# A change to a kernel

A Trainium2 kernel in raw Bass. Each change is traced through the code before it is run; then its result is given, and at the end why.

## The inputs

The reference program's inputs, by name, type and shape:

~~~text
x: float32 [1250, 1024]
src: int32 [21250]
dst: int32 [21250]
edge_type_8: int32 [21250]
edge_weight: float32 [21250]
L0_gnn_wenc: float32 [500, 1024]
L0_gnn_benc: float32 [500]
L0_gnn_wdec: float32 [1024, 500]
L0_gnn_bdec: float32 [1024]
L0_gnn_conv_weight: float32 [500, 500]
L0_gnn_lin_weight: float32 [500, 500]
L0_ffn_w1: float32 [4, 1024, 512]
L0_ffn_b1: float32 [4, 512]
L0_ffn_w2: float32 [4, 512, 1024]
L0_ffn_b2: float32 [4, 1024]
L0_ffn_wr: float32 [1024, 4]
L0_ffn_br: float32 [4]
L1_gnn_weight: float32 [8, 1024, 1024]
L1_gnn_root: float32 [1024, 1024]
L1_gnn_bias: float32 [1024]
L1_gnn_w_gate: float32 [2048, 1024]
L1_gnn_b_gate: float32 [1024]
L1_ffn_gate_w: float32 [8, 1024]
L1_ffn_gate_b: float32 [8]
L1_ffn_expert_bias: float32 [8]
L1_ffn_w1: float32 [8, 1024, 512]
L1_ffn_b1: float32 [8, 512]
L1_ffn_w2: float32 [8, 512, 1024]
L1_ffn_b2: float32 [8, 1024]
~~~

## The kernel

This version passes the check below. Parts that the changes do not touch are left out, as marked.

~~~python
from contextlib import ExitStack
import concourse.bass as bass
import numpy as np
from concourse import mybir
F32 = mybir.dt.float32
F32R = mybir.dt.float32r
BF16 = mybir.dt.bfloat16
I32 = mybir.dt.int32
U32 = mybir.dt.uint32
ALU = mybir.AluOpType
ACT = mybir.ActivationFunctionType
AX = mybir.AxisListType
P = 128
N_NODES = 1250
D = 1024
NT = -(-N_NODES // P)
NPAD = NT * P
LAST = N_NODES - (NT - 1) * P
KD = D // P
HALF = 512
# ... lines 21 to 24 left out
N_EDGES = 21250
ET = -(-N_EDGES // P)
RING = 8
# ... lines 28 to 34 stand in the diff
KH = HID // P
E1 = 8
TSLOTS = -(-((N_NODES + E1 * (P - 1)) // P) // 2) * 2
# ... lines 38 to 42 left out
MOEG = [(7, 3), (0, 4), (4, 3)]
MOE_POS = [0, 3, 7]
SUMROW = LAST
# ... lines 46 to 48 left out
SPLIT_Y = 2 * E0 * len(MOEG)
SPLIT_ROOT = SPLIT_Y + 2 * REL
SPLIT_GATE = SPLIT_ROOT + 2
SPLIT_TOP = SPLIT_GATE + 2
# ... lines 53 to 62 left out
A_UP = A_LIN + NT
A_Y = A_UP + E0 * KH * len(MOEG)
V_PRE = 0
V_DEC = 1
V_ROUTE = V_DEC + 2 * NT
V_DOWN = V_ROUTE + len(TOKG) + 1
V_ROOT = V_DOWN + E0 * 2 * NT
V_GATE0 = V_ROOT + 2 * NT
V_GATE = V_GATE0 + 2 * NT
V_ROUTE2 = V_GATE + 2 * NT
V_PRE2 = V_ROUTE2 + len(TOKG) + 1
# ... lines 74 to 83 stand in the diff
        def sb(name, shape, dt=F32):
            return ctx.enter_context(nc.sbuf_tensor(name, shape, dt))
        def sem(name):
            return ctx.enter_context(nc.semaphore(name))
# ... lines 88 to 90 left out
        y_dram = dram("y_rows", (NPAD, REL, D))
        inv_dram = dram("inv_count", (NPAD, REL))
        x3_dram = dram("x3_rows", (NPAD, D))
        gate0_dram = dram("gate0_rows", (NPAD, D))
        xn_dram = dram("xn_rows", (NPAD, D))
# ... lines 96 to 102 stand in the diff
            at[region] = base
            base += 4 * n
        sb("arena", [P, sum(size.values())])
        def place(name, region, shape, dt=F32, skip=0):
            return nc.alloc_sbuf_tensor_at(name, shape, dt, offset=at[region] + 4 * skip)
        X = place("X", "x", [P, NT, D])
        XT = place("XT", "xt", [P, KD, NPAD])
        U = place("U", "u", [P, NT * D])
# ... lines 111 to 117 stand in the diff
        xl = place("xl", "u", [P, KD, NPAD], F32R)
        wh = place("wh", "w", [P, 8, HALF], F32R)
        wl = place("wl", "w", [P, 8, HALF], F32R, skip=8 * HALF)
        raw = place("raw", "room", [P, 8, HALF])
        score_rows = place("score_rows", "xn", [8, NPAD])
        score_rows2 = place("score_rows2", "u", [8, NPAD])
        hh = place("hh", "xn", [P, KH, HALF], F32R)
        hl = place("hl", "os", [P, KH, HALF], F32R)
# ... lines 126 to 132 stand in the diff
        gate0_tile = place("gate0_tile", "w", [P, 2, D], skip=6 * D)
        u_rows = X
        hT = U[:, 0:KE * NPAD].rearrange("p (c n) -> p c n", c=KE)
# ... lines 136 to 148 left out
        e_key = scratch(ET)
        e_hot = scratch(NT * ET)
        e_cum = scratch(NT * ET)
        e_pos = scratch(ET)
        e_lane = scratch(ET)
        e_slot = scratch(ET)
# ... lines 155 to 157 left out
        e_pack = e_key
        perm_lane = room[:, :, 0:P]
        perm_val = room[:, :, P:P + 2 * SLOTS]
        iota_free = sb("iota_free", [P, SLOTS])
        iota_part = sb("iota_part", [P, 1])
# ... lines 163 to 169 stand in the diff
        l_w = sb("l_w", [P, SLOTS])
        l_src = sb("l_src", [P, SLOTS], I32)
        l_row8 = sb("l_row8", [P, SLOTS], I32)
        l_rel = sb("l_rel", [P, SLOTS])
        l_row = sb("l_row", [P, SLOTS])
        l_tile = sb("l_tile", [P, SLOTS], I32)
        l_inv_at = sb("l_inv_at", [P, SLOTS], I32)
        l_inv = sb("l_inv", [P, SLOTS])
        l_tmp = sb("l_tmp", [P, SLOTS])
# ... lines 179 to 185 stand in the diff
        prei = sb("prei", [P, 2, NT], I32)
        stats = sb("stats", [P, 2, 2, 6])
        mv = sb("mv", [P, NT, 2])
        std = sb("std", [P, NT])
        rstd = sb("rstd", [P, NT])
        b_enc = sb("b_enc", [P, KE])
# ... lines 192 to 198 stand in the diff
        b_route = sb("b_route", [P, E0])
        w_route2 = sb("w_route2", [P, KD, E1])
        b_route2 = sb("b_route2", [P, 2, E1])
        logits = sb("logits", [P, NT, 8])
        top = sb("top", [P, NT, 8])
# ... lines 204 to 222 left out
        b_rgcn = XN[:, 1, :]
        b_gate = XN[:, 0, :]
# ... lines 225 to 239 left out
        tok_raw2 = [place("tok_raw2_0", "xt", [P, KH, HALF], skip=16 * HALF), place("tok_raw2_1", "xn", [P, KH, HALF])]
        last_rows = [W[:].rearrange("p b (c n) -> p (b c) n", n=D)[:, m, :] for m in range(8)] + [XN[:, m, :] for m in range(NT - 8)]
        moe_rows = XT[:].rearrange("p k n -> p (k n)").rearrange("p (m n) -> p m n", m=NT)
        pairs = [ctx.enter_context(nc.psum_tensor(f"pair{i}", [P, D], F32)) for i in range(4)]
        banks = [pairs[i // 2][:, (i % 2) * HALF:(i % 2 + 1) * HALF] for i in range(8)]
# ... lines 245 to 250 stand in the diff
        def sems(n, *names):
            return [[sem(f"{x}{i}") for i in range(n)] for x in names]
        edges_in, consts_in, bias_in, pad_zero = map(sem, ("edges_in", "consts_in", "bias_in", "pad_zero"))
        (x_in,) = sems(3, "x_in")
        w_in, tok_rows_in, tok_bias_in = sems(2, "w_in", "tok_rows_in", "tok_bias_in")
# ... lines 256 to 261 stand in the diff
        room_zero = sem("room_zero")
        iota_done, consts_ready = sem("iota_done"), sem("consts_ready")
        stats_ready, std_ready, xn_ready = sem("stats_ready"), sem("std_ready"), sem("xn_ready")
        t_full, t_read = sem("t_full"), sem("t_read")
        a_full, a_read = sem("a_full"), sem("a_read")
        v_full, v_read = sem("v_full"), sem("v_read")
# ... lines 268 to 271 left out
        at_ready, issued = sem("at_ready"), sem("issued")
        hot1_ready = sem("hot1_ready")
        hot_ready, slot_added = sem("hot_ready"), sem("slot_added")
        slot_summed = sem("slot_summed")
        inv_ready, inv_stored = sem("inv_ready"), sem("inv_stored")
        inv_in, inv_kept, inv_listed = sem("inv_in"), sem("inv_kept"), sem("inv_listed")
# ... lines 278 to 286 left out
        csum_ready = sem("csum_ready")
        tok_high_ready = sem("tok_high_ready")
# ... lines 289 to 295 stand in the diff
        uh_ready = sem("uh_ready")
        (tiles_in,) = sems(2, "tiles_in")
# ... lines 298 to 305 left out
        def os_uses(k, n):
            return (n - k + 3) // 4
        @block.sync
        def _(sp):
            for dst, src in ((e_dst, a["dst"]), (e_src, a["src"]), (e_typ, a["edge_type_8"]), (e_w, a["edge_weight"])):
                sp.dma_start(dst, src.rearrange("(p t) -> p t", t=ET)).then_inc(edges_in, 16)
            tiles = a["x"][0:(NT - 1) * P, :].rearrange("(m p) d -> p m d", p=P)
            for i in range(2):
                lo, hi = (0, 4) if i == 0 else (4, NT - 1)
# ... lines 315 to 319 left out
            def wide(ap):
                return ap.rearrange("(k p) n -> p k n", p=P)
# ... lines 322 to 344 left out
            with sp.Fori(0, E0) as e:
                for g in range(len(MOEG)):
                    i = len(MOEG) * e + g
                    sp.wait_ge(wl_ready, 16 * i + 1)
                    src = a["L0_ffn_w1"][bass.ds(e, 1), :, :].rearrange("e (k p) n -> p (e k) n", p=P)
                    sp.dma_start(raw[:], src).then_inc(raw_in, 16)
                    sp.wait_ge(wl_ready, 16 * i + 9)
                    for h in range(2):
                        src = a["L0_ffn_w2"][bass.ds(e, 1), :, h * HALF:(h + 1) * HALF].rearrange("e (k p) n -> p (e k) n", p=P)
                        sp.dma_start(raw[:, h * KH:(h + 1) * KH, :], src).then_inc(raw_in, 16)
            def relation(r, h):
                src = a["L1_gnn_weight"][bass.ds(r, 1), :, h * HALF:(h + 1) * HALF]
                sp.dma_start(raw[:], src.rearrange("r (k p) n -> p (r k) n", p=P)).then_inc(raw_in, 16)
            sp.wait_ge(wl_ready, 8 * SPLIT_Y + 1)
            relation(0, 0)
            sp.wait_ge(stats_ready, 3)
            sp.dma_start(x3_dram.rearrange("(m p) d -> p m d", p=P), X[:]).then_inc(x3_stored, 16)
            sp.wait_ge(wl_ready, 8 * SPLIT_Y + 9)
            relation(0, 1)
            with sp.Fori(1, REL) as r:
                for h in range(2):
                    sp.wait_ge(wl_ready, 16 * r + (8 * SPLIT_Y + 8 * h + 1))
                    relation(r, h)
            sp.wait_ge(t_read, T_LN3 + 2 * NT)
            sp.dma_start(b_rgcn, a["L1_gnn_bias"].partition_broadcast(P)).then_inc(bias_in, 16)
            sp.dma_start(b_gate, a["L1_gnn_b_gate"].partition_broadcast(P)).then_inc(bias_in, 16)
# ... lines 371 to 385 stand in the diff
                sp.dma_start(x3_tile[:, m % 2, :], x3_dram[m * P:(m + 1) * P, :]).then_inc(tiles_in[m % 2], 16)
                sp.dma_start(gate0_tile[:, m % 2, :], gate0_dram[m * P:(m + 1) * P, :]).then_inc(tiles_in[m % 2], 16)
            def weights(new, loads, arrived):
                sp.sem_inc(sp_turn, 1)
                with sp.If(new != 0):
                    for dst, src in loads:
                        sp.dma_start(dst, src).then_inc(arrived, 16)
                with sp.Else():
                    sp.sem_inc(arrived, 16 * len(loads))
# ... lines 395 to 414 left out
        def _(pool):
# ... lines 416 to 430 left out
            pool.memset(room[:], 0.0).then_inc(room_zero, 1)
            pool.wait_ge(list_zero, 16)
            pool.wait_ge(scatter_ready, 1)
            for n, t in enumerate(range(ET - SCATTERED, ET)):
                if n:
# ... lines 436 to 455 stand in the diff
            for s in range(SLOTS):
                if s >= RING0:
                    pool.wait_ge(slot_summed, s + 1)
                pool.indirect_dma_start(rows_h2[:, s % RING0, :], None, h2_dram,
                                        bass.IndirectOffsetOnAxis(ap=l_src[:, s:s + 1], axis=0)
                                        ).then_inc(rows_in[s % RING0], 16)
            pool.wait_ge(inv_stored, 16)
            pool.wait_ge(a_full, A_Y + 1)
            inv_rows = inv_dram.rearrange("n (r o) -> (n r) o", o=1)
            with pool.Fori(0, SLOTS // RING) as i:
                pool.tensor_copy(at_ring[:, 0, :], l_inv_at[:, bass.ds(RING * i, RING)]).then_inc(at_ready, 1)
                pool.wait_ge(at_ready, i + 1)
                pool.sem_inc(issued, 1)
                for k in range(RING):
                    pool.indirect_dma_start(inv_ring[:, k:k + 1], None, inv_rows,
                                            bass.IndirectOffsetOnAxis(ap=at_ring[:, 0, k:k + 1], axis=0)
                                            ).then_inc(inv_in, 16)
                pool.wait_ge(inv_in, 16 * RING * (i + 1))
                pool.sem_inc(issued, 1)
                pool.tensor_copy(l_inv[:, bass.ds(RING * i, RING)], inv_ring[:, :]).then_inc(inv_kept, 1)
# ... lines 476 to 488 stand in the diff
                    pool.sem_inc(issued, 1)
                    pool.tensor_copy(at_ring[:, 0, b:b + 1], tok_list[:, bass.ds(2 * i + b, 1)]).then_inc(at_ready, 1)
                    pool.wait_ge(at_ready, rounds + 2 * i + b + 1)
                    pool.sem_inc(issued, 1)
# ... lines 493 to 496 left out
            for k in range(4):
                pool.wait_ge(os_out[k], 16 * os_uses(k, total))
# ... lines 499 to 503 left out
        def _(pe):
            mm = nc.tensor.matmul
# ... lines 506 to 517 left out
            def transpose_x(base):
                for m in range(NT):
                    pe.wait_ge(xn_ready, (base_ln[base]) * NT + m + 1)
                    row = last_rows[m] if base == T_LN4 else XN[:, m % 2, :]
# ... lines 522 to 609 left out
            def expert(e, sum_constants=False):
                for g, (m0, tiles) in enumerate(MOEG):
# ... lines 612 to 644 left out
                    if g == 0 and sum_constants:
                        pe.wait_ge(v_read, 2 * NT * e + V_DOWN + 2 * tiles)
                        for h in range(2):
                            cols = slice(h * HALF, (h + 1) * HALF)
# ... lines 649 to 656 left out
            def split_unit(u, bank, full, read, base):
                for m in range(NT):
                    cols = slice(m * P, (m + 1) * P)
                    pe.wait_ge(read, base + (m - 1))
                    for k in range(KD):
                        if m == 0:
                            pe.wait_ge(wl_ready, 8 * u + (k + 2))
                        o = bank[m % 2]
                        mm(o, xh[:, k, cols], wh[:, k, :], start=(k == 0), stop=False)
                        mm(o, xl[:, k, cols], wh[:, k, :], start=False, stop=False)
                        last = mm(o, xh[:, k, cols], wl[:, k, :], start=False, stop=(k == KD - 1))
                        if m == NT - 1 and k < KD - 1:
                            last.then_inc(w_free, 1)
                    last.then_inc(full, 1)
# ... lines 671 to 693 stand in the diff
                    transpose4(T_U + 2 * m + j, [u_rows[:, m, (4 * j + q) * P:(4 * j + q + 1) * P] for q in range(4)])
            transpose_u(0)
            for m in range(NT):
# ... lines 697 to 699 left out
                for h in range(2):
                    q = V_GATE + 2 * m + h
                    pe.wait_ge(v_read, q - 1)
                    for k in range(KD):
                        if m == 0:
                            pe.wait_ge(gate_l_ready, 8 * h + k + 1)
# ... lines 706 to 773 left out
        def _(act):
            def copy(dst, src, func=ACT.Copy, **kw):
                return nc.scalar.activation(dst, src, func, **kw)
# ... lines 777 to 854 left out
            def split_h(u, full, group):
                act.wait_ge(raw_in, 16 * u + (RAW_Y + 16))
                for k in range(KD):
                    if k < KD - 1:
                        act.wait_ge(w_free, 7 * u + (FREE_Y - 7 + k + 1))
                    else:
                        act.wait_ge(full, group)
                    piece_h(k)
            with act.Fori(0, REL) as r:
                for h in range(2):
                    for m in range(NT):
# ... lines 866 to 870 left out
                        act.wait_ge(os_out[k], 16 * (2 * NT // 4) * r + 16 * (n // 4))
                        act.wait_ge(a_full, 2 * NT * r + (A_Y + j + 1))
                        copy(OS[:, k, :], a_bank[(A_Y + j) % 2][:]).then_inc(a_read, 1)
# ... lines 874 to 894 stand in the diff
                    act.wait_ge(t_full, q + 1)
# ... lines 896 to 903 stand in the diff
            roots(4)
            for m in range(NT):
                act.wait_ge(xn_ready, 3 * NT + m + 1)
# ... lines 907 to 912 left out
            def take(n, parity, dst, func=ACT.Copy):
                act.wait_ge(t_full, n + (T_SLOT + 1))
                copy(dst, tok_bank[parity][:].rearrange("p (q n) -> p q n", q=4), func).then_inc(tok_high_ready, 1)
# ... lines 916 to 934 left out
            def tok_slot_step(i, b, final=False):
                s = 2 * i + b
                if not final:
                    at = slot_new[0:1, s + 1:s + 2] if isinstance(i, int) else slot_new[0:1, bass.ds(s + 1, 1)]
# ... lines 939 to 964 left out
        def _(dve):
            v = nc.vector
            steps = [0]
            def link(ins):
                steps[0] += 1
                ins.then_inc(dve_step, 1)
                dve.wait_ge(dve_step, steps[0])
# ... lines 972 to 984 left out
            def normalise(n, base, kept=False, split=False):
                dve.wait_ge(std_ready, n)
                link(v.reciprocal(rstd[:], std[:]))
                for m in range(NT):
                    if m >= 2 and not kept:
                        dve.wait_ge(t_full, base + 2 * m - 2)
                    row = last_rows[m] if kept else XN[:, m % 2, :]
                    v.tensor_scalar(row, X[:, m, :], mv[:, m, 0:1], rstd[:, m:m + 1],
                                    ALU.subtract, ALU.mult).then_inc(xn_ready, 1)
# ... lines 994 to 996 left out
                    x_low(NT - 1, base)
            def keep_scores(q, n, rows):
# ... lines 999 to 1005 stand in the diff
                link(last)
                link(v.tensor_tensor_scan(cum, onehot, onehot, 0.0, ALU.add, ALU.max))
                ends = cum.rearrange("p (g t) -> p g t", t=cols)[:, :, cols - 1]
                v.memset(pre[:, 2, 0:1], 0.0)
                v.tensor_copy(pre[:, 2, 1:groups], ends[:, 0:groups - 1])
                link(v.tensor_copy(pre[:, 0, gs], ends))
# ... lines 1012 to 1020 stand in the diff
                v.sem_inc(v_read, 1)
                link(v.scalar_tensor_tensor(pre[:, 3, gs], pre[:, 7, gs], 1.0, pre[:, 2, gs], ALU.subtract, ALU.subtract))
                for g in range(groups):
                    part = slice(g * cols, (g + 1) * cols)
                    last = v.scalar_tensor_tensor(onehot[:, part], cum[:, part], pre[:, 3, g:g + 1], onehot[:, part], ALU.add, ALU.mult)
                v.scalar_tensor_tensor(tmp, key, float(groups), far, ALU.is_ge, ALU.mult)
                link(last)
                link(v.tensor_reduce(pos, onehot.rearrange("p (g t) -> p t g", t=cols), AX.X, ALU.add))
                link(v.tensor_tensor(pos, pos, tmp, ALU.add))
# ... lines 1030 to 1044 left out
            v.tensor_scalar(pad_mask[:, 1:2], pad_mask[:, 0:1], -1.0, 1.0, ALU.mult, ALU.add).then_inc(consts_ready, 1)
# ... lines 1046 to 1050 left out
            def first_ln():
                for m in range(NT):
                    if m in (0, 4, NT - 1):
                        dve.wait_ge(x_in[(0, 4, NT - 1).index(m)], 16)
# ... lines 1055 to 1061 stand in the diff
            link(v.tensor_copy(e_lane, e_dst))
            link(v.tensor_scalar(e_dst, e_t0, 7, None, ALU.arith_shift_right))
            link(v.tensor_copy(e_slot, e_dst))
            link(v.scalar_tensor_tensor(e_pack, e_src, float(REL), e_typ, ALU.mult, ALU.add))
# ... lines 1066 to 1072 left out
            v.sem_inc(scatter_ready, 1)
            dve.wait_ge(list_zero, 16)
            def permute(t, k, first=False):
                if not first:
                    dve.wait_ge(perm_done, t - 3)
                col = (lambda ap: ap[:, t:t + 1]) if isinstance(t, int) else (lambda ap: ap[:, bass.ds(t, 1)])
# ... lines 1079 to 1098 left out
            def make_hots(lo):
                col = lambda ap: ap[:, lo:lo + BATCH]
                ks = slice(lo % RING, lo % RING + BATCH)
                def wide(ap, n):
                    return ap.unsqueeze(2).broadcast_to([P, BATCH, n])
# ... lines 1104 to 1106 left out
                v.tensor_tensor(hot1[:, ks, :], iota(P), wide(col(l_row), P), ALU.is_equal).then_inc(hot1_ready, 1)
            tile_regs = [dve.alloc_register(f"tile{k}") for k in range(BATCH)]
            def add_slots(lo):
                regs = [tile_regs[s % BATCH] for s in range(lo, lo + BATCH)]
                dve.reg_load(regs, l_tile[0:1, lo:lo + BATCH])
                tiles = [dve.snap(r, min_val=0, max_val=NT - 1) for r in regs]
                for s, t in zip(range(lo, lo + BATCH), tiles):
                    dve.wait_ge(slot_summed, RING0 + s + 1)
                    if s > 0:
# ... lines 1116 to 1124 stand in the diff
                make_hots(lo)
            v.memset(agg, 0.0).then_inc(agg_zero, 1)
            dve.wait_ge(agg_zero, 1)
            for lo in range(0, SLOTS, BATCH):
                if lo in LIN_AT:
                    m = LIN_AT.index(lo)
                    dve.wait_ge(slot_added, lo)
                    dve.wait_ge(a_full, A_LIN + m + 1)
                    v.tensor_tensor(agg[:, m, :], a_bank[(A_LIN + m) % 2][:], agg[:, m, :], ALU.add).then_inc(a_read, 1)
                    dve.wait_ge(a_read, A_LIN + m + 1)
# ... lines 1135 to 1137 left out
            dve.wait_ge(slot_added, SLOTS)
# ... lines 1139 to 1145 left out
            for m in range(NT):
                for h in range(2):
                    q = V_DEC + 2 * m + h
                    cols = slice(h * HALF, (h + 1) * HALF)
# ... lines 1150 to 1192 left out
            def expert(e, final=False):
# ... lines 1194 to 1201 left out
                for g, (m0, tiles) in enumerate(MOEG):
                    i = len(MOEG) * e + g
                    sum_group = m0 + tiles == NT
                    for c in range(KH):
# ... lines 1206 to 1210 left out
                        high = hh[:, c, 0:tiles * P]
                        dve.wait_ge(a_read, KH * i + (A_UP + c + 1))
                        if sum_group:
                            col = (NT - 1 - m0) * P + SUMROW
# ... lines 1215 to 1222 left out
                    for m in range(m0, m0 + tiles):
                        for h in range(2):
                            j = 2 * (MOE_POS[g] + m - m0) + h
                            cols = slice(h * HALF, (h + 1) * HALF)
# ... lines 1227 to 1239 left out
                    if final and g > 0:
                        dve.wait_ge(v_read, 2 * NT * e + V_DOWN + 2 * (MOE_POS[g] + tiles))
# ... lines 1242 to 1248 left out
            def split_l(u):
                for k in range(KD):
                    piece_l(u, k)
# ... lines 1252 to 1301 stand in the diff
                    u_low(m + 1)
                dve.wait_ge(tiles_in[b], 32 * (m // 2) + 32)
                link(v.tensor_scalar(xn_tile[:, b, :], x3_tile[:, b, :], mv[:, m, 0:1], rstd[:, m:m + 1], ALU.subtract, ALU.mult))
                dve.wait_ge(tanh_ready, m + 1)
                link(v.tensor_tensor(mixed[:, b, :], mixed[:, b, :], xn_tile[:, b, :], ALU.subtract))
                for h in range(2):
                    q = V_GATE + 2 * m + h
                    cols = slice(h * HALF, (h + 1) * HALF)
                    dve.wait_ge(v_full, q + 1)
                    v.tensor_tensor(gate0_tile[:, b, cols], gate0_tile[:, b, cols], v_bank[q % 2][:], ALU.add).then_inc(v_read, 1)
                dve.wait_ge(v_read, V_GATE + 2 * m + 2)
# ... lines 1313 to 1453 left out
~~~

## The check

Each version is built for the chip and then run in the instruction-level simulator with its race detector on. The run must end, and the outputs must be finite and agree with the reference within bounds. A version can fail by a data race, a semaphore race, a deadlock, NaN or inf, wrong values, a read of memory that it has not written, or a refusal by the build. The simulator fills memory that was never written with NaN and refuses most reads of bytes that still belong to an earlier tile. The race detector takes semaphore waits and drains, with what follows from them, as order. Queue order serves between TensorE's matmuls and transposes, except in the row-tile case below; on another engine it does not order a compute instruction's write after an earlier compute instruction's read, whatever the distance. It also counts as data races, when nothing orders them, two engines on one PSUM bank and 32-partition quadrant, reads included; two matmuls from different row tiles of one tiling mode into one bank and quadrant; and two Pool instructions in which different Q7 cores both read or both write the same 16 partitions, the cores being counted from each operand's start partition. A wait on an engine's compute instruction covers its earlier compute instructions. Most reads of SBUF or PSUM bytes last written under another tensor's name are refused, padding included.

## Change 1, to the kernel above

~~~diff
--- before.py
+++ after.py
@@ -28,7 +28,12 @@
 RING0 = 16
 BATCH = 4
 SCATTERED = 47
-SLOTS = -(-((N_EDGES + NT * (P - 1)) // P) // RING) * RING
+PAIRS = (N_EDGES + NT * (2 * P - 1)) // (2 * P)
+SLOTS = 2 * PAIRS
+RING1 = 5
+CHANGE, END = 8, 16
+UNIT_SLOTS = 4 * (NT - 1) + CHANGE
+assert SLOTS % RING == 0 and 4 * UNIT_SLOTS + END - CHANGE == SLOTS
 REL = 8
 E0 = 4
 HID = 512
@@ -74,10 +79,13 @@
 V_LIST2 = V_PRE2 + 1
 V_SLOT = V_LIST2 + 1
 O_Y = NT
-O_GATE0 = O_Y + 2 * NT * REL
-O_MOE = O_GATE0 + 2 * NT
+O_MOE = O_Y + 2 * NT * REL
 RAW_Y = 16 * 3 * E0 * len(MOEG)
 FREE_Y = 13 * E0 * len(MOEG)
+def halved(s):
+    return s % 6 != 5
+def halved_before(s):
+    return s - s // 6
 def build(nc, a, out):
     ctx = ExitStack()
     with ctx:
@@ -96,7 +104,7 @@
         moe_dram = dram("moe_rows", (TSLOTS * P, D))
         list_rows = (P - 1) * SLOTS + (int(NOWHERE) >> 7) + ET
         list_dram = dram("list_rows", (list_rows + 1, 2))
-        size = dict(x=NT * D, xt=NT * D, u=NT * D, w=8 * D, room=4 * D, xn=2 * D, os=4 * HALF)
+        size = dict(x=NT * D, xt=NT * D, u=NT * D, w=8 * D, room=4 * D, xn=2 * D, os=4 * HALF, b2=D, hot=RING * P, sel=P)
         base = -(-nc.sbuf_base // 32) * 32
         at = {}
         for region, n in size.items():
@@ -111,7 +119,6 @@
         W = place("W", "w", [P, 2, 8 * HALF])
         room = place("room", "room", [P, 4, D])
         rows_h2 = XT[:].rearrange("p k n -> p (k n)")[:, 0:RING0 * EMBP].rearrange("p (b n) -> p b n", n=EMBP)
-        rows_y = W[:].rearrange("p b (c n) -> p (b c) n", n=D)
         XN = place("XN", "xn", [P, 2, D])
         OS = place("OS", "os", [P, 4, HALF])
         xh = place("xh", "xt", [P, KD, NPAD], F32R)
@@ -126,7 +133,14 @@
         h_raw = place("h_raw", "os", [P, KH, HALF])
         gate_h = [place(f"gate_h{h}", r, [P, 8, HALF], F32R) for h, r in enumerate(("xt", "u"))]
         gate_l = [place(f"gate_l{h}", r, [P, 8, HALF], F32R, skip=8 * HALF) for h, r in enumerate(("xt", "u"))]
-        raw1 = [place(f"raw1_{h}", r, [P, 4, HALF], skip=16 * HALF) for h, r in enumerate(("xt", "u"))]
+        gate_raw = [place(f"gate_raw{h}", r, [P, 8, HALF], skip=8 * HALF) for h, r in enumerate(("xt", "u"))]
+        unit_raw = place("unit_raw", "w", [P, 8, HALF], skip=8 * HALF)
+        y_at = [("room", i * D) for i in range(4)] + [("xn", D)]
+        rows_y = [place(f"rows_y{i}", r, [P, D], skip=n) for i, (r, n) in enumerate(y_at)]
+        low_y = [place(f"low_y{i}", r, [P, D], F32R, skip=n) for i, (r, n) in enumerate(y_at)]
+        high_y = [place("high_y0", "b2", [P, D], F32R), place("high_y1", "os", [P, D], F32R, skip=2 * HALF)]
+        hot01 = place("hot01", "hot", [P, RING, P], F32R)
+        hot_inv = place("hot_inv", "sel", [P, P])
         uh = place("uh", "w", [P, 2, KD, P], F32R)
         ul = place("ul", "w", [P, 2, KD, P], F32R, skip=2 * D)
         x3_tile = place("x3_tile", "w", [P, 2, D], skip=4 * D)
@@ -163,7 +177,7 @@
         ident = sb("ident", [P, P])
         before = sb("before", [P, P])
         ones = sb("ones", [P, P])
-        sel_sum = sb("sel_sum", [P, P])
+        sel_sum = place("sel_sum", "sel", [P, P])
         pad_mask = sb("pad_mask", [P, 3])
         eps = sb("eps", [P, 1])
         l_pack = sb("l_pack", [P, SLOTS], I32)
@@ -179,7 +193,7 @@
         at_ring = sb("at_ring", [P, 2, RING], I32)
         inv_ring = sb("inv_ring", [P, RING])
         hot = XN[:, 0, :].rearrange("p (c n) -> p c n", n=P)
-        hot1 = sb("hot1", [P, RING, P], BF16)
+        hot1 = place("hot1", "hot", [P, RING, P], BF16)
         hotr = sb("hotr", [P, RING, REL], BF16)
         count = sb("count", [P, NT, REL])
         pre = sb("pre", [P, 8, NT])
@@ -192,7 +206,7 @@
         b_up = sb("b_up", [P, E0 * KH])
         g_up = sb("g_up", [P, E0 * KH])
         g_up2 = sb("g_up2", [P, E0 * KH])
-        b2_rows = sb("b2_rows", [E0, D])
+        b2_rows = place("b2_rows", "b2", [E0, D])
         w_route = sb("w_route", [P, KD, E0])
         route_h = sb("route_h", [P, KD, E0], F32R)
         route_l = sb("route_l", [P, KD, E0], F32R)
@@ -245,6 +259,7 @@
         a_bank, v_bank, t_bank = banks[0:2], banks[2:4], banks[4:6]
         sum_bank = [banks[2], banks[3], banks[6], banks[7]]
         list_bank = banks[6]
+        sum_pair = [pairs[0], pairs[2], pairs[3]]
         perm_iota = banks[7][:, 0:SLOTS]
         sum_iota = banks[4][:, 0:P]
         tok_bank = banks[4:7]
@@ -256,6 +271,11 @@
         xn_stored = sem("xn_stored")
         (os_out,) = sems(4, "os_out")
         (rows_in,) = sems(RING0, "rows_in")
+        (y_in,) = sems(RING1, "y_in")
+        (gate0_out,) = sems(2, "gate0_out")
+        unit_in, gate_in = sem("unit_in"), sem("gate_in")
+        u_init = sem("u_init")
+        high_ready, low_ready, hot_inv_ready = sem("high_ready"), sem("low_ready"), sem("hot_inv_ready")
         agg_zero = sem("agg_zero")
         list_zero, scatter_ready, scattered, list_in = map(sem, ("list_zero", "scatter_ready", "scattered", "list_in"))
         (moe_in,) = sems(NT, "moe_in")
@@ -289,7 +309,7 @@
         x3_stored = sem("x3_stored")
         route_parts_ready = sem("route_parts_ready")
         xh_ready = sem("xh_ready")
-        raw_in, raw1_in = sem("raw_in"), sem("raw1_in")
+        raw_in = sem("raw_in")
         w_free = sem("w_free")
         wh_ready, wl_ready = sem("wh_ready"), sem("wl_ready")
         gate_h_ready, gate_l_ready = sem("gate_h_ready"), sem("gate_l_ready")
@@ -371,15 +391,33 @@
             root = [a["L1_gnn_root"][:, h * HALF:(h + 1) * HALF] for h in range(2)]
             bottom = [a["L1_gnn_w_gate"][D:2 * D, h * HALF:(h + 1) * HALF] for h in range(2)]
             top = [a["L1_gnn_w_gate"][0:D, h * HALF:(h + 1) * HALF] for h in range(2)]
-            for u, src in zip(range(SPLIT_ROOT, SPLIT_TOP + 1), root + bottom + top):
-                sp.wait_ge(wl_ready, 8 * u + 1)
-                sp.dma_start(raw[:], wide(src)).then_inc(raw_in, 16)
+            sp.wait_ge(wl_ready, 8 * SPLIT_ROOT + 1)
+            sp.dma_start(raw[:], wide(root[0])).then_inc(raw_in, 16)
+            def next_unit(j, src):
+                sp.wait_ge(w_free, FREE_Y + 7 * (2 * REL + j) - 3)
+                sp.dma_start(unit_raw[:, 0:4, :], wide(src[0:4 * P, :])).then_inc(unit_in, 16)
+                sp.wait_ge(v_full, V_ROOT + j * NT)
+                sp.dma_start(unit_raw[:, 4:8, :], wide(src[4 * P:8 * P, :])).then_inc(unit_in, 16)
+            def gate0_out_tile(n):
+                h, m = divmod(n, NT)
+                sp.wait_ge(v_read, V_GATE0 + n + 1)
+                sp.dma_start(gate0_dram[m * P:(m + 1) * P, h * HALF:(h + 1) * HALF], OS[:, n % 2, :]).then_inc(gate0_out[n % 2], 16)
+            next_unit(1, root[1])
+            next_unit(2, bottom[0])
+            for n in range(NT - 2):
+                gate0_out_tile(n)
+            next_unit(3, bottom[1])
+            for n in range(NT - 2, 2 * NT - 2):
+                gate0_out_tile(n)
             sp.wait_ge(v_full, V_GATE)
-            for j in range(2):
-                sp.dma_start(raw1[j][:], wide(top[1][4 * j * P:4 * (j + 1) * P, :])).then_inc(raw1_in, 16)
-            sp.wait_ge(slot_summed, RING0 + 2 * SLOTS)
-            for k in range(4):
-                sp.wait_ge(os_out[k], 16 * os_uses(k, O_MOE))
+            for h in range(2):
+                for j in range(2):
+                    rows = slice(4 * j * P, 4 * (j + 1) * P)
+                    sp.dma_start(gate_raw[h][:, 4 * j:4 * j + 4, :], wide(top[h][rows, :])).then_inc(gate_in, 16)
+            for n in range(2 * NT - 2, 2 * NT):
+                gate0_out_tile(n)
+            for k in range(2):
+                sp.wait_ge(gate0_out[k], 16 * NT)
             for m in range(NT):
                 if m >= 2:
                     sp.wait_ge(mixed_ready, m - 1)
@@ -436,20 +474,6 @@
                     pool.wait_ge(perm_done, n * (PERMUTED - 8) // SCATTERED)
                 pool.indirect_dma_start(list_dram, bass.IndirectOffsetOnAxis(ap=e_at[:, t:t + 1], axis=0),
                                         e_rec[:, t, :], None).then_inc(scattered, 16)
-            def gather_slots(table, at_list, rows, done, rounds_done):
-                with pool.Fori(0, SLOTS // (2 * RING)) as i:
-                    for half in range(2):
-                        pool.tensor_copy(at_ring[:, half, :], at_list[:, bass.ds(2 * RING * i + half * RING, RING)]).then_inc(at_ready, 1)
-                        for k in range(RING):
-                            if k % BATCH == 0:
-                                pool.wait_ge(slot_summed, done + 2 * RING * i + half * RING + k + BATCH + RING0 - RING)
-                                pool.sem_inc(issued, 1)
-                            if k == 0:
-                                pool.wait_ge(at_ready, rounds_done + 2 * i + half + 1)
-                                pool.sem_inc(issued, 1)
-                            pool.indirect_dma_start(rows(k), None, table,
-                                                    bass.IndirectOffsetOnAxis(ap=at_ring[:, half, k:k + 1], axis=0)
-                                                    ).then_inc(rows_in[k], 16)
             pool.wait_ge(list_ready, 1)
             for k in range(4):
                 pool.wait_ge(os_out[k], 16 * os_uses(k, NT))
@@ -476,13 +500,25 @@
                 pool.wait_ge(inv_kept, i + 1)
                 pool.sem_inc(issued, 1)
             pool.sem_inc(inv_listed, 1)
+            pool.wait_ge(x3_stored, 16)
+            pool.wait_ge(xn_ready, 3 * NT)
+            pool.wait_ge(bias_in, 48)
+            for m in range(NT):
+                pool.tensor_copy(u_rows[:, m, :], b_rgcn).then_inc(u_init, 1)
+            pool.wait_ge(u_init, NT)
+            pool.wait_ge(wl_ready, 8 * SPLIT_ROOT + 9)
             for k in range(4):
-                pool.wait_ge(os_out[k], 16 * os_uses(k, O_GATE0))
-            pool.wait_ge(v_full, V_GATE)
-            gather_slots(y_dram.rearrange("n r d -> (n r) d"), l_row8, lambda k: rows_y[:, k, :], SLOTS, SLOTS // RING)
+                pool.wait_ge(os_out[k], 16 * os_uses(k, O_MOE))
+            y_rows = y_dram.rearrange("n r d -> (n r) d")
+            for s in range(SLOTS):
+                if s >= RING1:
+                    pool.wait_ge(slot_summed, RING0 + SLOTS + s - RING1 + 1)
+                pool.indirect_dma_start(rows_y[s % RING1][:], None, y_rows,
+                                        bass.IndirectOffsetOnAxis(ap=l_row8[:, s:s + 1], axis=0)
+                                        ).then_inc(y_in[s % RING1], 16)
             pool.wait_ge(tok_list_ready, 1)
             pool.wait_ge(xn_stored, 16 * NT)
-            rounds = 2 * SLOTS // RING
+            rounds = SLOTS // RING
             with pool.Fori(0, TSLOTS // 2) as i:
                 for b in range(2):
                     pool.wait_ge(t_full, T_SLOT + 3 * (2 * i + b) - 4)
@@ -671,23 +707,49 @@
             with pe.Fori(0, REL) as r:
                 for h in range(2):
                     split_unit(2 * r + (SPLIT_Y + h), [a_bank[(A_Y + j) % 2] for j in range(2)], a_full, a_read, 2 * NT * r + (A_Y + h * NT))
+            def sum_slot(s):
+                p = s // 2
+                if s % 2 == 0 and p >= 3:
+                    pe.wait_ge(slot_added, SLOTS + p - 2)
+                o = sum_pair[p % 3]
+                first, last = s % 2 == 0, s % 2 == 1
+                if halved(s):
+                    pe.wait_ge(hot1_ready, SLOTS // BATCH + s // BATCH + 1)
+                    pe.wait_ge(low_ready, halved_before(s) + 1)
+                    hot_s, high, low = hot01[:, s % RING, :], high_y[halved_before(s) % 2], low_y[s % RING1]
+                    for h in range(2):
+                        cols = slice(h * HALF, (h + 1) * HALF)
+                        mm(o[:, cols], hot_s, high[:, cols], start=first, stop=False)
+                    for h in range(2):
+                        cols = slice(h * HALF, (h + 1) * HALF)
+                        done = mm(o[:, cols], hot_s, low[:, cols], start=False, stop=last)
+                else:
+                    pe.wait_ge(hot_inv_ready, s // 6 + 1)
+                    pe.wait_ge(y_in[s % RING1], 16 * (s // RING1 + 1))
+                    for h in range(2):
+                        cols = slice(h * HALF, (h + 1) * HALF)
+                        done = mm(o[:, cols], hot_inv[:], rows_y[s % RING1][:, cols], start=first, stop=last)
+                done.then_inc(slot_summed, 1)
+            pe.wait_ge(a_read, A_Y + 2 * NT * REL)
             for j in range(4):
-                split_unit(SPLIT_ROOT + j, [v_bank[(V_ROOT + i) % 2] for i in range(2)], v_full, v_read, V_ROOT + j * NT)
-            pe.wait_ge(v_read, V_GATE)
-            def slot_sum2(i, k, first=False):
-                done = SLOTS + RING * i + k
-                if not first or k >= 4:
-                    pe.wait_ge(slot_added, done - 3)
-                pe.wait_ge(hot_ready, done + 1)
-                pe.wait_ge(rows_in[k], 16 * i + 16 * (SLOTS // RING0) + 16)
-                pair = pairs[(k + 1) % 4]
-                mm(pair[:, 0:HALF], hot[:, k, :], rows_y[:, k, 0:HALF], start=True, stop=True)
-                mm(pair[:, HALF:D], hot[:, k, :], rows_y[:, k, HALF:D], start=True, stop=True).then_inc(slot_summed, 1)
-            for k in range(RING):
-                slot_sum2(0, k, first=True)
-            with pe.Fori(1, SLOTS // RING) as i:
-                for k in range(RING):
-                    slot_sum2(i, k)
+                for m in range(NT):
+                    cols = slice(m * P, (m + 1) * P)
+                    o = v_bank[(V_ROOT + j * NT + m) % 2]
+                    pe.wait_ge(v_read, V_ROOT + j * NT + m - 1)
+                    for k in range(KD):
+                        if m == 0:
+                            pe.wait_ge(wl_ready, 8 * (SPLIT_ROOT + j) + (k + 2))
+                        mm(o, xh[:, k, cols], wh[:, k, :], start=(k == 0), stop=False)
+                        mm(o, xl[:, k, cols], wh[:, k, :], start=False, stop=False)
+                        last = mm(o, xh[:, k, cols], wl[:, k, :], start=False, stop=(k == KD - 1))
+                        if k == KD - 1:
+                            last.then_inc(v_full, 1)
+                        elif m == NT - 1:
+                            last.then_inc(w_free, 1)
+                        if m > 0 and k % 2 == 1:
+                            sum_slot(UNIT_SLOTS * j + 4 * (m - 1) + k // 2)
+                for s in range(CHANGE if j < 3 else END):
+                    sum_slot(UNIT_SLOTS * j + 4 * (NT - 1) + s)
             pe.wait_ge(agg_ready, 2)
             def transpose_u(m):
                 for j in range(2):
@@ -874,21 +936,27 @@
                         act.wait_ge(a_read, 2 * NT * r + (A_Y + j + 1))
                         act.dma_start(y_dram[m * P:(m + 1) * P, bass.ds(r, 1), h * HALF:(h + 1) * HALF],
                                       OS[:, k:k + 1, :]).then_inc(os_out[k], 16)
-            for j in range(4):
-                for m in range(NT):
-                    if m == NT - 1 and j < 3:
-                        split_h(SPLIT_ROOT - SPLIT_Y + j + 1, v_full, V_ROOT + (j + 1) * NT)
-                    if j >= 2:
-                        act.wait_ge(v_read, V_ROOT + j * NT + m + 1)
-                        k = (O_GATE0 + (j - 2) * NT + m) % 4
-                        act.dma_start(gate0_dram[m * P:(m + 1) * P, (j - 2) * HALF:(j - 1) * HALF], OS[:, k, :]).then_inc(os_out[k], 16)
-            act.wait_ge(v_full, V_GATE)
-            act.wait_ge(raw_in, RAW_Y + 16 * (SPLIT_TOP - SPLIT_Y + 1))
-            for k in range(KD):
-                copy(gate_h[0][:, k, :], raw[:, k, :]).then_inc(gate_h_ready, 1)
-            act.wait_ge(raw1_in, 32)
-            for k in range(KD):
-                copy(gate_h[1][:, k, :], raw1[k // 4][:, k % 4, :]).then_inc(gate_h_ready, 1)
+            act.wait_ge(inv_listed, 1)
+            for s in range(SLOTS):
+                if halved(s):
+                    n = halved_before(s)
+                    act.wait_ge(y_in[s % RING1], 16 * (s // RING1 + 1))
+                    if n >= 2:
+                        before_s = next(t for t in range(s - 1, -1, -1) if halved(t) and halved_before(t) == n - 2)
+                        act.wait_ge(slot_summed, RING0 + SLOTS + before_s + 1)
+                    copy(high_y[n % 2][:], rows_y[s % RING1][:], scale=l_inv[:, s:s + 1]).then_inc(high_ready, 1)
+                j, at = divmod(s + 1, UNIT_SLOTS)
+                if at == 0 and j < 4:
+                    for k in range(KD):
+                        if k % 4 == 0:
+                            act.wait_ge(unit_in, 32 * (j - 1) + 16 * (k // 4 + 1))
+                        copy(wh[:, k, :], unit_raw[:, k, :]).then_inc(wh_ready, 1)
+                if s in (SLOTS - 6, SLOTS - 1):
+                    h = (0, 1)[s == SLOTS - 1]
+                    for k in range(KD):
+                        if k % 4 == 0:
+                            act.wait_ge(gate_in, 32 * h + 16 * (k // 4 + 1))
+                        copy(gate_h[h][:, k, :], gate_raw[h][:, k, :]).then_inc(gate_h_ready, 1)
             for m in range(NT):
                 for j in range(2):
                     q = T_U + 2 * m + j
@@ -896,8 +964,6 @@
                     if m >= 2:
                         act.wait_ge(v_full, V_GATE + 2 * m - 2)
                     copy(uh[:, m % 2, 4 * j:4 * j + 4, :], t_bank[q % 2][:].rearrange("p (q n) -> p q n", q=4)).then_inc(uh_ready, 1)
-                if m == 0:
-                    act.wait_ge(gate_l_ready, KD)
                 if m >= 2:
                     act.wait_ge(mixed_ready, m - 1)
                 nc.scalar.activation(mixed[:, m % 2, :], u_rows[:, m, :], ACT.Tanh).then_inc(tanh_ready, 1)
@@ -999,7 +1065,7 @@
                 for g, (lo, cnt) in enumerate(TOKG):
                     dve.wait_ge(v_full, q + g + 1)
                     v.tensor_copy(rows[0:n, lo:lo + cnt], v_bank[(q + g) % 2][0:n, 0:cnt]).then_inc(v_read, 1)
-            def sort(key, groups, cols, onehot, cum, pos, bank, full, tmp, far, between=lambda: None):
+            def sort(key, groups, cols, onehot, cum, pos, bank, full, tmp, far, between=lambda: None, rows=P):
                 gs = slice(0, groups)
                 for g in range(groups):
                     last = v.tensor_scalar(onehot[:, g * cols:(g + 1) * cols], key, float(g), None, ALU.is_equal)
@@ -1012,9 +1078,9 @@
                 v.tensor_tensor(pre[:, 1, gs], pre[:, 0, gs], pre[:, 2, gs], ALU.subtract).then_inc(counts_ready, 1)
                 between()
                 dve.wait_ge(v_full, full + 1)
-                link(v.tensor_scalar(prei[:, 0, gs], bank[:, 16:16 + groups], float(P - 1), None, ALU.add))
-                link(v.tensor_scalar(prei[:, 1, gs], prei[:, 0, gs], 7, None, ALU.arith_shift_right))
-                link(v.tensor_copy(pre[:, 4, gs], prei[:, 1, gs]))
+                link(v.tensor_scalar(prei[:, 0, gs], bank[:, 16:16 + groups], float(rows - 1), None, ALU.add))
+                link(v.tensor_scalar(prei[:, 1, gs], prei[:, 0, gs], rows.bit_length() - 1, None, ALU.arith_shift_right))
+                link(v.tensor_scalar(pre[:, 4, gs], prei[:, 1, gs], float(rows // P), None, ALU.mult))
                 link(v.tensor_tensor_scan(pre[:, 5, gs], pre[:, 4, gs], pre[:, 4, gs], 0.0, ALU.add, ALU.max))
                 link(v.tensor_tensor(pre[:, 6, gs], pre[:, 5, gs], pre[:, 4, gs], ALU.subtract))
                 link(v.scalar_tensor_tensor(pre[:, 7, gs], pre[:, 6, gs], float(P), bank[:, 0:groups], ALU.mult, ALU.add))
@@ -1055,7 +1121,7 @@
                     last = ln_stats(m)
                 last.then_inc(stats_ready, 1)
                 normalise(1, T_LN1)
-            sort(e_key, NT, ET, e_hot, e_cum, e_pos, v_bank[0], V_PRE, e_lane, e_slot, first_ln)
+            sort(e_key, NT, ET, e_hot, e_cum, e_pos, v_bank[0], V_PRE, e_lane, e_slot, first_ln, 2 * P)
             slot_groups(l_tile[:], l_tmp[:], SLOTS, NT)
             link(v.tensor_copy(e_t0, e_pos))
             link(v.tensor_scalar(e_dst, e_t0, P - 1, None, ALU.bitwise_and))
@@ -1116,9 +1182,6 @@
                         dve.wait_ge(slot_added, s)
                     v.tensor_tensor(agg[:, bass.ds(t, 1), :], sum_bank[s % 4][:].rearrange("p (o n) -> p o n", o=1),
                                     agg[:, bass.ds(t, 1), :], ALU.add).then_inc(slot_added, 1)
-            def make_hot(i, k):
-                col = (lambda ap: ap[:, RING * i + k:RING * i + k + 1]) if isinstance(i, int) else (lambda ap: ap[:, bass.ds(RING * i + k, 1)])
-                v.tensor_scalar(hot[:, k, :], iota_free[:, 0:P], col(l_row), col(l_inv), ALU.is_equal, ALU.mult).then_inc(hot_ready, 1)
             dve.wait_ge(t_read, T_LN1 + 2 * NT)
             link(v.tensor_copy(sum_iota, iota_free[:, 0:P]))
             for lo in range(0, RING, BATCH):
@@ -1252,50 +1315,95 @@
             with dve.Fori(0, REL) as r:
                 for h in range(2):
                     split_l(2 * r + (SPLIT_Y + h + 1))
+            pair_regs = [dve.alloc_register(f"pair_tile{k}") for k in range(BATCH)]
+            def pair_tiles(lo):
+                dve.reg_load(pair_regs, l_tile[0:1, lo:lo + BATCH])
+                return [dve.snap(r, min_val=0, max_val=NT - 1) for r in pair_regs[0::2]]
+            def serve(s):
+                if s % BATCH == 0:
+                    if s >= RING:
+                        dve.wait_ge(slot_summed, RING0 + SLOTS + s - BATCH)
+                    ks = slice(s % RING, s % RING + BATCH)
+                    row = l_row[:, s:s + BATCH].unsqueeze(2).broadcast_to([P, BATCH, P])
+                    at = iota_free[:, 0:P].unsqueeze(1).broadcast_to([P, BATCH, P])
+                    v.tensor_tensor(hot01[:, ks, :], at, row, ALU.is_equal).then_inc(hot1_ready, 1)
+                if halved(s):
+                    n = halved_before(s)
+                    dve.wait_ge(high_ready, n + 1)
+                    v.scalar_tensor_tensor(low_y[s % RING1][:], rows_y[s % RING1][:], l_inv[:, s:s + 1],
+                                           high_y[n % 2][:].bitcast(F32), ALU.mult, ALU.subtract).then_inc(low_ready, 1)
+                else:
+                    if s >= 6:
+                        dve.wait_ge(slot_summed, RING0 + SLOTS + s - 5)
+                    v.tensor_scalar(hot_inv[:], iota_free[:, 0:P], l_row[:, s:s + 1], l_inv[:, s:s + 1],
+                                    ALU.is_equal, ALU.mult).then_inc(hot_inv_ready, 1)
+            def add_pair(p, tile, evicted):
+                dve.wait_ge(slot_summed, RING0 + SLOTS + 2 * p + 2)
+                dve.wait_ge(slot_added, SLOTS + p)
+                dve.wait_ge(v_read, V_ROOT + evicted)
+                v.tensor_tensor(u_rows[:, bass.ds(tile, 1), :], sum_pair[p % 3][:].rearrange("p (o n) -> p o n", o=1),
+                                u_rows[:, bass.ds(tile, 1), :], ALU.add).then_inc(slot_added, 1)
+            def evict(q, added):
+                j, m = divmod(q, NT)
+                o = v_bank[(V_ROOT + q) % 2]
+                cols = slice((j % 2) * HALF, (j % 2 + 1) * HALF)
+                dve.wait_ge(v_full, V_ROOT + q + 1)
+                if j < 2:
+                    dve.wait_ge(slot_added, SLOTS + added)
+                    v.tensor_tensor(u_rows[:, m, cols], o[:], u_rows[:, m, cols], ALU.add).then_inc(v_read, 1)
+                else:
+                    n = q - 2 * NT
+                    if n >= 2:
+                        dve.wait_ge(gate0_out[n % 2], 16 * (n // 2))
+                    v.tensor_tensor(OS[:, n % 2, :], o[:], b_gate[:, cols], ALU.add).then_inc(v_read, 1)
+            AHEAD = 3
+            tiles = {}
+            def step(s, evicted):
+                if s % BATCH == 2:
+                    tiles[0], tiles[1] = pair_tiles(s - 2)
+                if s % 2 == 0 and s > 0:
+                    add_pair((s - 2) // 2, tiles[((s - 2) // 2) % 2], min(evicted, 2 * NT))
+                if s + AHEAD < SLOTS:
+                    serve(s + AHEAD)
             dve.wait_ge(bias_in, 48)
-            dve.wait_ge(x3_stored, 16)
+            for k in range(2):
+                dve.wait_ge(os_out[k], 16 * os_uses(k, O_MOE))
+            dve.wait_ge(inv_listed, 1)
+            dve.wait_ge(u_init, NT)
+            for s in range(AHEAD):
+                serve(s)
             for j in range(4):
                 for m in range(NT):
-                    if m == NT - 1 and j < 3:
-                        split_l(SPLIT_ROOT + j + 1)
-                    q = V_ROOT + j * NT + m
-                    cols = slice((j % 2) * HALF, (j % 2 + 1) * HALF)
-                    if j < 2:
-                        dve.wait_ge(v_full, q + 1)
-                        v.tensor_tensor(u_rows[:, m, cols], v_bank[q % 2][:], b_rgcn[:, cols], ALU.add).then_inc(v_read, 1)
-                    else:
-                        n = O_GATE0 + (j - 2) * NT + m
-                        dve.wait_ge(os_out[n % 4], 16 * (n // 4))
-                        dve.wait_ge(v_full, q + 1)
-                        v.tensor_tensor(OS[:, n % 4, :], v_bank[q % 2][:], b_gate[:, cols], ALU.add).then_inc(v_read, 1)
-            dve.wait_ge(inv_listed, 1)
-            dve.wait_ge(v_read, V_GATE)
-            for k in range(RING):
-                make_hot(0, k)
-            def add_slot2(i, k, first=False):
-                t = dve.value_load(l_tile[0:1, k:k + 1] if first else l_tile[0:1, bass.ds(RING * i + k, 1)], min_val=0, max_val=NT - 1)
-                dve.wait_ge(slot_summed, RING * i + (SLOTS + RING0 + k + 1))
-                dve.wait_ge(slot_added, RING * i + (SLOTS + k))
-                v.tensor_tensor(u_rows[:, bass.ds(t, 1), :], pairs[(k + 1) % 4][:].rearrange("p (o n) -> p o n", o=1),
-                                u_rows[:, bass.ds(t, 1), :], ALU.add).then_inc(slot_added, 1)
-            with dve.Fori(0, SLOTS // RING - 1) as i:
-                for k in range(RING):
-                    add_slot2(i, k)
-                    make_hot(i + 1, k)
-            for k in range(RING):
-                add_slot2(SLOTS // RING - 1, k)
-            dve.wait_ge(slot_added, 2 * SLOTS)
+                    if m == 0 and j > 0:
+                        for k in range(KD):
+                            dve.wait_ge(wh_ready, 8 * (SPLIT_ROOT + j) + (k + 1))
+                            v.tensor_tensor(wl[:, k, :], unit_raw[:, k, :], wh[:, k, :].bitcast(F32), ALU.subtract).then_inc(wl_ready, 1)
+                    for i in range(4 if m > 0 else 0):
+                        s = UNIT_SLOTS * j + 4 * (m - 1) + i
+                        step(s, j * NT + m - (i < 2))
+                        if i == 1:
+                            evict(j * NT + m - 1, s // 2)
+                for i in range(CHANGE if j < 3 else END):
+                    s = UNIT_SLOTS * j + 4 * (NT - 1) + i
+                    step(s, (j + 1) * NT - (i < 2))
+                    if i == 1:
+                        evict((j + 1) * NT - 1, s // 2)
+            add_pair(PAIRS - 1, tiles[1], 2 * NT)
+            dve.wait_ge(slot_added, SLOTS + PAIRS)
             v.sem_inc(agg_ready, 1)
-            for k in range(2 * KD):
+            def gate_low(k):
                 dve.wait_ge(gate_h_ready, k + 1)
                 h, k8 = divmod(k, KD)
-                src = raw[:, k8, :] if h == 0 else raw1[k8 // 4][:, k8 % 4, :]
-                v.tensor_tensor(gate_l[h][:, k8, :], src, gate_h[h][:, k8, :].bitcast(F32), ALU.subtract).then_inc(gate_l_ready, 1)
+                v.tensor_tensor(gate_l[h][:, k8, :], gate_raw[h][:, k8, :], gate_h[h][:, k8, :].bitcast(F32), ALU.subtract).then_inc(gate_l_ready, 1)
             def u_low(m):
                 for j in range(2):
                     part = (slice(None), m % 2, slice(4 * j, 4 * j + 4), slice(None))
                     second_part(ul[part], uh[part], T_U + 2 * m + j, (uh_ready, 2 * m + j + 1))
+            for k in range(4):
+                gate_low(k)
             u_low(0)
+            for k in range(4, 2 * KD):
+                gate_low(k)
             for m in range(NT):
                 b = m % 2
                 if m + 1 < NT:
~~~

### Trace

1. The hunks in order.
   - Constants: SLOTS, RING1, UNIT_SLOTS, `halved`. O_GATE0 is dropped.
   - Regions b2, hot and sel. New aliases unit_raw, gate_raw, rows_y, low_y, high_y, hot01, hot_inv. sel_sum, hot1 and b2_rows move into regions.
   - sum_pair over pairs 0, 2, 3. New semaphores y_in, gate0_out, unit_in, gate_in, u_init, high_ready, low_ready, hot_inv_ready.
   - SP: root[0] goes through raw, later units through unit_raw, gate0 stores move to SP, gate tops go to gate_raw.
   - Pool: fills u_rows from b_rgcn, gathers y rows in a ring of 5, `rounds` shrinks.
   - PE: slot sums are woven into the four root/gate units.
   - ACT: makes high_y, then wh for units 1 to 3 and gate_h.
   - DVE: sort takes `rows=2*P`; serve, add_pair, evict and step are new; the gate low parts are reordered.

2. Constants. NT = 10, so PAIRS = (21250 + 2550)//256 = 92 and SLOTS = 184. UNIT_SLOTS = 4*9 + 8 = 44, and 4*44 + 8 = 184. 184 % 8 = 0, so the asserts hold. Rounding ten groups up to 256 needs at most 92 pairs. In the sort, 255 is added, the shift is 8 and the result is multiplied by 2, which gives whole pairs. perm_val ends at 128 + 368 = 496 of 1024. SBUF growth is about 2 KiB for hot plus eight columns per list; the total cannot be formed from the printed lines.

3. Does unit_raw, which lies on wl, overwrite live weights? next_unit(1) waits w_free FREE_Y + 7*17 - 3 = FREE_Y + 112 + 4. That is 16 finished units plus k = 0..3 of the last m of unit 16. Pieces 0..3 of wh and wl are then free. The second half waits `v_full, V_ROOT + j * NT`, the end of unit j-1. DVE then rewrites each piece in place as wl after ACT's wh. Closed.

4. Who initialises the rows? Pool copies b_rgcn (XN[:,1]) to u_rows after x3_stored, xn_ready 3*NT and bias_in 48. It then waits u_init 10 before rows_y[4] lands on XN[:,1]. rows_y[0..3] lie on raw; `wl_ready, 8 * SPLIT_ROOT + 9` says that root[0] has been consumed. The os_out waits free OS before high_y1 is written. Every row arrives under rows_y, and low_y and high_y are written before PE reads them. Closed.

5. PSUM. The sum pairs are 0, 2 and 3, while the unit banks are pair 1. PE waits `a_read, A_Y + 2 * NT * REL` before pair 0, and slot_added SLOTS+p-2 before a pair is reused. The non-halved slot, s % 6 == 5, is always odd, so it never starts a pair. VectorE takes one PSUM input per add. Closed.

6. Do the tile registers match? pair_tiles runs at s % 4 == 2. At s = 2 it loads the tiles of slots 0 and 2, and add_pair(0) uses tiles[0]. At s = 4 add_pair(1) uses tiles[1], and s = 6 reloads. The waits inside evict match too: at s = 5, pairs 0 and 1 have been added and `s // 2` is 2.

7. SP and gate0. Unit 3's weights follow gate0 tiles 0..7, which DVE evicts by m = 8 of unit 2. Tile 8's eviction needs gate0_out[0] = 64, met by tiles 0, 2, 4, 6. Tile 10 needs 80, met by tile 8 after next_unit(3). This chain has no cycle of its own.

8. First trips of the slot pipeline. DVE serves slots 0, 1 and 2 beforehand. serve(2) waits high_ready 3. ACT's high for slot 2 has n = 2 and waits for slot 0's sum, since high_y has two buffers. PE reaches slot 0 in unit 0 at m = 1, k = 1; unit 0's wl is already complete and v_read V_ROOT is already met. It proceeds.
   step(0) serves slot 3, whose high needs slot 1. step(1) serves slot 4, whose high needs slot 2. In general step(s) serves s+3, and its high needs slot s+1 summed when no non-halved slot lies between.

9. Middle trip. step(7) serves slot 10: n = 9, and buffer reuse needs n = 7, which is slot 8. PE sums slot 8 at m = 3, k = 1 after v_read V_ROOT + 2. evict(1) has already run at m = 2, i = 1. It proceeds.

10. What happens at the change of unit? In unit 0 the trailing loop of DVE runs i = 0..7, so s = 36..43. Its last call, step(43), runs serve(46). 46 % 6 = 4, so slot 46 is halved, with n = 46 - 7 = 39. DVE therefore executes `dve.wait_ge(high_ready, n + 1)`, which is 40.

11. Who posts that 40th increment? ACT at s = 46 first waits `slot_summed, RING0 + SLOTS + before_s + 1`. before_s is the halved slot with count 37. Slot 45 has count 38 and slot 44 has 44 - 7 = 37, so before_s = 44. Slot 44 must be summed before high_y[39 % 2] can be rewritten.

12. When does PE sum slot 44? The change loop of unit 0 sums slots 36..43. Slot 44 is UNIT_SLOTS*1 + 4*0 + 0, issued in unit 1 at m = 1, k = 1. Before it, m = 0 must run all eight k, each waiting `wl_ready, 8 * (SPLIT_ROOT + 1) + (k + 2)`, up to 8*SPLIT_ROOT + 17. After unit 0's weights the count is 8*SPLIT_ROOT + 9, the value Pool waits for. The missing eight come only from DVE's block `if m == 0 and j > 0`, which stands after step(43) in DVE's own program.

13. The cycle: DVE at serve(46) waits for ACT's high 46. ACT waits for PE's slot 44. PE waits for unit 1's wl. That wl is later in the stream of DVE, which is stopped. Could a baseline on slot_summed loosen it? The removed code also waited `SLOTS + RING0 + k + 1` for layer-1 slot k, so RING0 + SLOTS is exact and 45 further increments are needed. PE has posted only 44, for slots 0..43. Could ACT be held by its wh copies instead? At s = 43 those need unit_in 32, which SP supplies after unit 0, so ACT passes them and stops at slot 46.

14. Weighing. The cycle depends on no timing: AHEAD = 3 reaches slot 46 while two high buffers demand slot 44, across the unit border. The aliases and PSUM accesses checked earlier are ordered, and no earlier fault appears in the printed lines. The forecast is that the run stops at the border between units 0 and 1.

Verdict before the run: it deadlocks (chance of passing: 4 in 100).

### Result

The version failed with a semaphore race.

~~~text
SemaphoreRace: Activation (I-10927) waits for semaphore $141 unit_in >= 16, which can be met by SP (I-230) (incremented it to 16) and also by SP (I-232) (incremented it to 32): on hardware the wait may pass after either.
~~~

## Trying a fix

The message names ACT's `unit_in` wait for 16 at s = 43, unit 1. SP's first-half load raises the count to 16, its second to 32. `next_unit` orders the second load after PE's `v_full`, but not after the first load's completion or ACT's wait, so either may supply the 16. SP must wait for the first half before issuing the second; this keeps the early half load. The four `gate_in` loads have the same slip. Steps 10 to 13 hold as well: behind the race, serve(46) in step(43) needs slot 44, while `wl` for unit 1 comes later on DVE. The border at 132 repeats it: serve(134) needs slot 132. The low parts must precede the last change step, when ACT can already supply `wh`.

~~~diff
--- before.py
+++ after.py
@@ -397,4 +397,5 @@
                 sp.wait_ge(w_free, FREE_Y + 7 * (2 * REL + j) - 3)
                 sp.dma_start(unit_raw[:, 0:4, :], wide(src[0:4 * P, :])).then_inc(unit_in, 16)
+                sp.wait_ge(unit_in, 32 * (j - 1) + 16)
                 sp.wait_ge(v_full, V_ROOT + j * NT)
                 sp.dma_start(unit_raw[:, 4:8, :], wide(src[4 * P:8 * P, :])).then_inc(unit_in, 16)
@@ -415,4 +416,5 @@
                     rows = slice(4 * j * P, 4 * (j + 1) * P)
                     sp.dma_start(gate_raw[h][:, 4 * j:4 * j + 4, :], wide(top[h][rows, :])).then_inc(gate_in, 16)
+                    sp.wait_ge(gate_in, 32 * h + 16 * j + 16)
             for n in range(2 * NT - 2, 2 * NT):
                 gate0_out_tile(n)
@@ -1375,8 +1377,4 @@
             for j in range(4):
                 for m in range(NT):
-                    if m == 0 and j > 0:
-                        for k in range(KD):
-                            dve.wait_ge(wh_ready, 8 * (SPLIT_ROOT + j) + (k + 1))
-                            v.tensor_tensor(wl[:, k, :], unit_raw[:, k, :], wh[:, k, :].bitcast(F32), ALU.subtract).then_inc(wl_ready, 1)
                     for i in range(4 if m > 0 else 0):
                         s = UNIT_SLOTS * j + 4 * (m - 1) + i
@@ -1386,4 +1384,8 @@
                 for i in range(CHANGE if j < 3 else END):
                     s = UNIT_SLOTS * j + 4 * (NT - 1) + i
+                    if i == CHANGE - 1 and j < 3:
+                        for k in range(KD):
+                            dve.wait_ge(wh_ready, 8 * (SPLIT_ROOT + j + 1) + (k + 1))
+                            v.tensor_tensor(wl[:, k, :], unit_raw[:, k, :], wh[:, k, :].bitcast(F32), ALU.subtract).then_inc(wl_ready, 1)
                     step(s, (j + 1) * NT - (i < 2))
                     if i == 1:
~~~

Each later load now follows the completion that the smaller count needs. Before step(43), DVE has served slots through 45 and evicted unit 0, so the moved `wl` block lets PE reach slot 44 and ACT release high 46; the border at 132 behaves alike. ACT's `wh` copies follow high 43 and need nothing from step(43). Buffers and totals stay unchanged. The remaining risk is another unordered access or a value error in left-out lines, later than this first stop. Chance of passing: 73 in 100.

The patched version passed the check.

The pass confirms the patched version in the check, not on a chip. The added waits cure the race while the early half load stays. They give up overlap among the four `gate_in` loads, and hold the last two gate0 stores behind them. No run tested the `gate_in` wait or the moved `wl` block alone. "The low parts must precede the last change step" is true at 44 and 132, not at 88: serve(90) needs slot 87. "Steps 10 to 13 hold as well" is true of the cycle, not of what step 13 says about `unit_in`.

## Why change 1 failed

The deciding rule is that a counted wait proves only what every possible source of the count has in common. An increment that it did not count, but that could meet the wait in place of a counted one, must come after the wait, or after the increments that it did count. The Trainium skill's DMA page gives the chip's reason: the SDMA engines finish independently, and two DMAs in flight on one semaphore can fill each other's count. A chip could then copy `unit_raw` into `wh` before all its bytes have landed.

Before the change each root and gate unit but the last, `top[1]`, was one load on `raw_in`, held back by `wl_ready, 8 * u + 1`; `top[1]` was two loads on `raw1_in`. Of these loads, only the two on `raw1_in` could be in flight together on one semaphore, and ACT waited for their total, 32.

The trace in hindsight. Step 13 went wrong. It says "At s = 43 those need unit_in 32, which SP supplies after unit 0, so ACT passes them". It took the total as enough and passed over the intermediate wait. Steps 3 and 7 checked when `unit_raw` may be overwritten and whether SP's chain closes, but not what each count proves. Step 14's "no earlier fault appears" is therefore false: ACT meets this wait after slot 43, before slot 46.

The deadlock arithmetic of steps 10 to 12 recounts correctly, and so does the cycle that step 13 draws from it. No run showed the cycle, since the race was reported first. The patched version does not have it: the `wl` block stands before step(43), and so ahead of serve(46).

To carry over. When several DMAs raise one semaphore, check for each intermediate threshold that the later DMA's increment is ordered after the wait, or after the increments that the wait counts; either is enough. Do this on each engine's waits before looking for a deadlock further along the same stream.
